# A change to a kernel

A Trainium2 kernel in raw Bass. Each change is traced through the code before it is run; then its result is given, and at the end why.

## The inputs

From the reference program:

~~~python
kernel_name = 'mk_hybrid_d2_jaxref_r8_7b93b3'
~~~

The reference program's inputs, by name, type and shape:

~~~text
L0_attn_a_inputs: float32 [1, 2048, 128]
L0_attn_a_ln1_scale: float32 [128]
L0_attn_a_ln1_bias: float32 [128]
L0_attn_a_wq: float32 [128, 16, 8]
L0_attn_a_wk: float32 [128, 16, 8]
L0_attn_a_wv: float32 [128, 16, 8]
L0_attn_a_wo: float32 [16, 8, 128]
L0_attn_a_ln2_scale: float32 [128]
L0_attn_a_ln2_bias: float32 [128]
L0_attn_a_w1: float32 [128, 512]
L0_attn_a_b1: float32 [512]
L0_attn_a_w2: float32 [512, 128]
L0_attn_a_b2: float32 [128]
L0_attn_b_Wq: float32 [128, 128]
L0_attn_b_Wk: float32 [128, 128]
L0_attn_b_Wv: float32 [128, 128]
L0_attn_b_Wo: float32 [128, 128]
L0_attn_b_rel: float32 [16, 129]
L0_attn_b_ln_gamma: float32 [128]
L0_attn_b_ln_beta: float32 [128]
L0_ffn_router_w: float32 [128, 16]
L0_ffn_wg_r: float32 [16, 128, 32]
L0_ffn_wu_r: float32 [16, 128, 32]
L0_ffn_wd_r: float32 [16, 32, 128]
L0_ffn_wg_s: float32 [2, 128, 64]
L0_ffn_wu_s: float32 [2, 128, 64]
L0_ffn_wd_s: float32 [2, 64, 128]
L1_attn_a_ln_gamma: float32 [128]
L1_attn_a_ln_beta: float32 [128]
L1_attn_a_w_qkv: float32 [128, 384]
L1_attn_a_w_out: float32 [128, 128]
L1_attn_a_qkscale: float32 []
L1_attn_b_W_qkv: float32 [384, 128]
L1_attn_b_W_o: float32 [128, 128]
L1_ffn_Wqkv: float32 [6, 128, 3072]
L1_ffn_q_scale: float32 [6, 64]
L1_ffn_k_scale: float32 [6, 64]
L1_ffn_Wo: float32 [6, 1024, 128]
L1_ffn_ln_g: float32 [6, 128]
L1_ffn_ln_b: float32 [6, 128]
L1_ffn_W1: float32 [6, 128, 682]
L1_ffn_b1: float32 [6, 682]
L1_ffn_W2: float32 [6, 341, 128]
L1_ffn_b2: float32 [6, 128]
~~~

## The kernel

This version passes the check below. Parts that the changes do not touch are left out, as marked.

~~~python
import itertools
from contextlib import ExitStack, contextmanager
import numpy as np
import concourse.bass as bass
from concourse import mybir
F32 = mybir.dt.float32
BF16 = mybir.dt.bfloat16
U32 = mybir.dt.uint32
ALU = mybir.AluOpType
ACT = mybir.ActivationFunctionType
AX = mybir.AxisListType
P = 128
T = 2048
NT = T // P
GW = 512
NG = T // GW
H = 16
DH = P // H
QUADS = H // 4
# ... lines 20 to 22 left out
LAYERS = 6
LH = 16
# ... lines 25 to 31 left out
PAD = WIN + 1
# ... lines 33 to 37 left out
def phase(nc, *names):
    with ExitStack() as ctx:
        sems = [ctx.enter_context(nc.semaphore(name=n, num=SEM_BASE + i)) for i, n in enumerate(names)]
        with nc.Block() as block:
            yield (block, *sems)
        nc.all_engine_barrier(sems_to_clear=range(SEM_BASE, SEM_BASE + len(names)))
def group(g):
    return slice(g * GW, (g + 1) * GW)
def load_constants(nc, pairs):
    with phase(nc, "loaded") as (block, loaded):
        @block.sync
        def _(sp):
            for dst, src in pairs:
                sp.dma_start(dst, src).then_inc(loaded, 16)
            sp.wait_ge(loaded, 16 * len(pairs))
def layer_norm(nc, c, src, dst, eps, gamma=None, beta=None, shift_from=None):
    with ExitStack() as ctx:
# ... lines 55 to 60 left out
        with phase(nc, "mean_ready", "centered", "squared", "var_ready", "log_ready", "rstd_ready",
# ... lines 62 to 65 left out
            def _(pe):
                def mean_of(g):
# ... lines 68 to 71 left out
                    pe.matmul(mean[:, g % 2, :], c.mean_w[:], src[:, group(g)],
                              start=True, stop=True).then_inc(mean_ready, 1)
                mean_of(0)
                for g in range(NG):
                    if g + 1 < NG:
# ... lines 77 to 90 left out
            def _(act):
                act.preload_act_table_set("natural_log_exp_and_others")
                for g in range(NG):
# ... lines 94 to 96 left out
                    act.activation(sq[:, g % 2, :], xc[:, group(g)], ACT.Square).then_inc(squared, 1)
                    if g >= 1:
                        rstd(act, g - 1)
                rstd(act, NG - 1)
            @block.vector
            def _(dve):
                def center(g):
# ... lines 104 to 106 left out
                    dve.tensor_tensor(xc[:, group(g)], src[:, group(g)], mean[:, g % 2, :],
                                      ALU.subtract).then_inc(centered, 1)
                if shift_from is not None:
                    for g in range(NG):
                        for rows, at in ((slice(0, HALF), PAD), (slice(HALF, P), PAD - 1)):
                            m = dve.tensor_copy(src[rows, group(g)], shift_from[rows, at + g * GW:at + (g + 1) * GW])
                        m.then_inc(taken, 1)
                center(0)
                for g in range(NG):
                    if g + 1 < NG:
# ... lines 117 to 119 left out
                    dve.tensor_tensor(dst[:, group(g)], xc[:, group(g)], rs[:, g % 2, :],
                                      ALU.mult).then_inc(normed, 1)
                    if gamma is not None:
                        dve.wait_ge(normed, g + 1)
                        dve.tensor_scalar(dst[:, group(g)], dst[:, group(g)], gamma, beta,
                                          ALU.mult, ALU.add).then_inc(scaled, 1)
def performer(nc, c, w, xn, ot):
    with ExitStack() as ctx:
        def sb(name, shape, dt=F32):
            return ctx.enter_context(on_chip(nc.sbuf_tensor, name, shape, dt))
# ... lines 130 to 144 left out
        with phase(nc, "init", "tile_in", "projected", "features", "kz_ready", "scored", "masked",
# ... lines 146 to 161 left out
            def _(pe):
                def tile(t):
# ... lines 164 to 177 left out
                    for q in range(QUADS):
# ... lines 179 to 192 left out
            def _(act):
                def tile(t):
                    act.wait_ge(attended, t + 1)
                    act.activation(ot[:, :, bass.ds(t * P, P)], o_ps[:].rearrange("p (q n) -> p q n", q=QUADS),
# ... lines 197 to 228 left out
def normalise_heads(nc, c, ot, at):
    with ExitStack() as ctx:
# ... lines 231 to 234 left out
        with phase(nc, "turned", "inverted", "divided", "back", "stored") as (
                block, turned, inverted, divided, back, stored):
            @block.tensor
            def _(pe):
                def turn(t):
                    if t >= 2:
                        pe.wait_ge(divided, t - 1)
                    for q in range(QUADS):
                        m = pe.transpose(tps[:, t % 2, q * P:(q + 1) * P], ot[:, q, t * P:(t + 1) * P], c.ident[:])
                    m.then_inc(turned, 1)
                turn(0)
                for t in range(NT):
                    if t + 1 < NT:
                        turn(t + 1)
# ... lines 249 to 266 left out
            def _(act):
                for g in range(NG):
                    act.wait_ge(back, 4 * g + 4)
                    act.activation(at[:, group(g)], aps[:, g % 2, :], ACT.Copy).then_inc(stored, 1)
def project_add(nc, w, src, dst, more):
    with ExitStack() as ctx:
        tmp = ctx.enter_context(on_chip(nc.sbuf_tensor, "pa_tmp", [P, T], F32))
        y = ctx.enter_context(on_chip(nc.psum_tensor, "pa_y", [P, NG, GW], F32))
        with phase(nc, "projected", "summed") as (block, projected, summed):
            @block.tensor
            def _(pe):
                for g in range(NG):
                    pe.matmul(y[:, g, :], w[:], src[:, group(g)], start=True, stop=True).then_inc(projected, 1)
            @block.vector
            def _(dve):
                n = 0
                for g in range(NG):
                    dve.wait_ge(projected, g + 1)
                    last = y[:, g, :]
                    for k, m in enumerate(more):
                        to = dst if k == len(more) - 1 else tmp
                        if k:
                            dve.wait_ge(summed, n)
                        dve.tensor_tensor(to[:, group(g)], last, m[:, group(g)], ALU.add).then_inc(summed, 1)
                        n += 1
                        last = to[:, group(g)]
def gelu_mlp(nc, c, w, xn, x1, x):
    with ExitStack() as ctx:
# ... lines 295 to 298 left out
        with phase(nc, "up", "gelu_done", "down", "biased", "summed") as (
                block, up, gelu_done, down, biased, summed):
            @block.tensor
            def _(pe):
                def first(g):
                    for j in range(4):
                        if g >= 1:
                            pe.wait_ge(gelu_done, 4 * g - 3 + j)
                        pe.matmul(hp[:, j, :], w.w1[:, j * P:(j + 1) * P], xn[:, group(g)],
                                  start=True, stop=True).then_inc(up, 1)
                first(0)
                for g in range(NG):
                    if g + 1 < NG:
# ... lines 312 to 320 left out
            def _(act):
                for g in range(NG):
# ... lines 323 to 329 left out
            def _(dve):
                for g in range(NG):
# ... lines 332 to 334 left out
                    dve.scalar_tensor_tensor(out=tmp[:], in0=yp[:, g % 2, :], scalar=c.v("a_b2"),
                                             in1=x1[:, group(g)], op0=ALU.add, op1=ALU.add).then_inc(biased, 1)
                    dve.wait_ge(biased, g + 1)
                    dve.tensor_tensor(x[:, group(g)], x[:, group(g)], tmp[:], ALU.add).then_inc(summed, 2)
def experts(nc, c, w, xn, x):
    with ExitStack() as ctx:
        def sb(name, shape, dt=F32):
            return ctx.enter_context(on_chip(nc.sbuf_tensor, name, shape, dt))
        comb_t = sb("moe_comb_t", [E, T])
        with ExitStack() as ctx2:
# ... lines 345 to 356 left out
            ct = ctx2.enter_context(on_chip(nc.psum_tensor, "moe_ct", [P, NG, GW], F32))
            with phase(nc, "routed", "shifted", "exps", "step", "comb_ready", "turned", "stored") as (
                    block, routed, shifted, exps, step, comb_ready, turned, stored):
# ... lines 360 to 369 left out
                def _(act):
# ... lines 371 to 373 left out
                    for g in range(NG):
                        act.activation(comb_t[:, group(g)], ct[0:E, g, :], ACT.Copy).then_inc(stored, 1)
                @block.vector
                def _(dve):
# ... lines 378 to 380 left out
                    def then(ins):
                        nonlocal n
                        n += 1
                        ins.then_inc(step, 1)
                        dve.wait_ge(step, n)
                    dve.wait_ge(routed, 1)
                    then(dve.tensor_reduce(st[:], lg[:], AX.X, ALU.max))
                    dve.tensor_tensor(pr[:], lg[:], spread(st[:, :, None]), ALU.subtract).then_inc(shifted, 1)
                    dve.wait_ge(exps, 1)
                    then(dve.tensor_reduce(st[:], pr[:], AX.X, ALU.add))
# ... lines 391 to 408 left out
        with ExitStack() as ctx3:
# ... lines 410 to 413 left out
            with phase(nc, "up_ready", "silu_done", "gated", "h_ready", "down", "summed") as (
                    block, up_ready, silu_done, gated, h_ready, down, summed):
                @block.tensor
                def _(pe):
                    def chunk(g, j):
# ... lines 419 to 423 left out
                        pe.matmul(gp[:, n % 2, :], wg, xn[:, group(g)], start=True, stop=True)
                        if j < 4:
                            pe.matmul(cp[:, n % 2, :], c.sel[:, j, :], comb_t[:, group(g)], start=True, stop=True)
                        pe.matmul(up[:, n % 2, :], wu, xn[:, group(g)], start=True, stop=True).then_inc(up_ready, 1)
# ... lines 428 to 435 left out
                    for g in range(NG):
# ... lines 437 to 440 left out
                    downs(NG - 1)
                @block.scalar
                def _(act):
                    for n in range(5 * NG):
# ... lines 445 to 448 left out
                def add_y(dve, g):
                    dve.wait_ge(down, g + 1)
                    dve.tensor_tensor(x[:, group(g)], yp[:, g % 2, :], x[:, group(g)], ALU.add).then_inc(summed, 1)
                @block.vector
                def _(dve):
                    for g in range(NG):
# ... lines 455 to 470 left out
                    add_y(dve, NG - 1)
def split_parts(nc, x, dram):
    with ExitStack() as ctx:
        parts = [ctx.enter_context(on_chip(nc.sbuf_tensor, f"sp_p{i}", [P, T], BF16)) for i in range(3)]
        rest = ctx.enter_context(on_chip(nc.sbuf_tensor, "sp_rest", [P, T], F32))
        with phase(nc, "rounded", "left", "stored") as (block, rounded, left, stored):
            @block.scalar
            def _(act):
                act.activation(parts[0][:], x[:], ACT.Copy).then_inc(rounded, 1)
                act.wait_ge(left, 1)
                act.activation(parts[1][:], rest[:], ACT.Copy).then_inc(rounded, 1)
            @block.vector
            def _(dve):
                dve.wait_ge(rounded, 1)
                dve.tensor_tensor(rest[:], x[:], parts[0][:], ALU.subtract).then_inc(left, 1)
                dve.wait_ge(left, 1)
                dve.wait_ge(rounded, 2)
                dve.tensor_tensor(parts[2][:], rest[:], parts[1][:], ALU.subtract).then_inc(left, 1)
            @block.sync
            def _(sp):
                sp.wait_ge(rounded, 1)
                sp.dma_start(dram[0], parts[0][:]).then_inc(stored, 16)
                sp.wait_ge(rounded, 2)
                sp.dma_start(dram[1], parts[1][:]).then_inc(stored, 16)
                sp.wait_ge(left, 2)
                sp.dma_start(dram[2], parts[2][:]).then_inc(stored, 16)
                sp.wait_ge(stored, 48)
def values(nc, wv, xn, v):
    with ExitStack() as ctx:
        vp = ctx.enter_context(on_chip(nc.psum_tensor, "va_ps", [P, NG, 4, P], F32))
        with phase(nc, "init", "projected", "stored") as (block, init, projected, stored):
            @block.tensor
            def _(pe):
                for t in range(NT):
                    m = pe.matmul(vp[:, t // 4, t % 4, :], xn[:, t * P:(t + 1) * P], wv[:], start=True, stop=True)
                    if t % 4 == 3:
                        m.then_inc(projected, 1)
            @block.gpsimd
            def _(pool):
                pool.memset(v[:], 1.0).then_inc(init, 1)
            @block.vector
            def _(dve):
                dve.wait_ge(init, 1)
                for g in range(NG):
                    dve.wait_ge(projected, g + 1)
                    dve.tensor_copy(v[:, 4 * g:4 * g + 4, 0:H * VW].rearrange("p t (h d) -> p t h d", h=H)[:, :, :, 0:DH],
                                    vp[:, g].rearrange("p t (h d) -> p t h d", h=H)).then_inc(stored, 1)
def near_tables(nc, c, io):
    n = 3 * P
    with ExitStack() as ctx:
        rel = ctx.enter_context(on_chip(nc.sbuf_tensor, "nt_rel", [H, 2, P + 1], F32))
        ext = ctx.enter_context(on_chip(nc.sbuf_tensor, "nt_ext", [H, 2, n], F32))
        rest = ctx.enter_context(on_chip(nc.sbuf_tensor, "nt_rest", [H, 2, n], F32))
        parts = ctx.enter_context(on_chip(nc.sbuf_tensor, "nt_parts", [H, 3, 2, n], BF16))
        with phase(nc, "loaded", "step", "stored") as (block, loaded, step, stored):
            @block.sync
            def _(sp):
                sp.dma_start(rel[:], io["rel"]).then_inc(loaded, 16)
                sp.wait_ge(step, 9)
                sp.dma_start(io["s_ext"].rearrange("a h k n -> h a k n"), parts[:]).then_inc(stored, 16)
                sp.wait_ge(stored, 16)
            @block.vector
            def _(dve):
                k = 0
                def then(ins):
                    nonlocal k
                    k += 1
                    ins.then_inc(step, 1)
                    dve.wait_ge(step, k)
                then(dve.memset(ext[:], 0.0))
                then(dve.memset(ext[:, 0, 0:P - 1], NEG))
                then(dve.memset(ext[:, 1, 2 * P:n], NEG))
                dve.wait_ge(loaded, 16)
                then(dve.tensor_scalar(ext[:, 0, P - 1:2 * P], rel[:, 0, :], rel[:, 0, P:P + 1], None, ALU.subtract))
                then(dve.tensor_scalar(ext[:, 1, P - 1:2 * P], rel[:, 1, :], rel[:, 0, P:P + 1], None, ALU.subtract))
                then(dve.tensor_copy(parts[:, 0], ext[:]))
                then(dve.tensor_tensor(rest[:], ext[:], parts[:, 0], ALU.subtract))
# ... lines 548 to 559 stand in the diff
        def sb(name, shape, dt=F32):
            return ctx.enter_context(on_chip(nc.sbuf_tensor, name, shape, dt))
        qs = sb("ca_q", [P, 2, 4, T], BF16)
# ... lines 563 to 572 stand in the diff
        a_ps = ctx.enter_context(on_chip(nc.psum_tensor, "ca_a", [P, 2, 2 * GW], F32))
# ... lines 574 to 584 stand in the diff
            def _(pool):
                pool.memset(qs[:].rearrange("p a h t -> p (a h t)").bitcast(F32), 0.0).then_inc(cleared, 1)
                pool.memset(ks[:].rearrange("p a h t -> p (a h t)").bitcast(F32), 0.0).then_inc(cleared, 1)
                pool.wait_ge(cleared, 2)
                pool.memset(ks[M_ROW:M_ROW + 3], 1.0).then_inc(cleared, 1)
            @block.sync
            def _(sp):
                def load(q):
                    for a in range(3):
                        for b in range(3):
                            r = (3 * a + b) * DH
                            for dst, src, part in ((qs, io["s_q"], a), (ks, io["s_k"], b)):
                                heads = src[part, q * 32:q * 32 + 32, :].rearrange("(h d) t -> d h t", h=4)
                                sp.dma_start(dst[r:r + DH, q % 2], heads).then_inc(loaded[q % 2], 16)
                    sp.dma_start(qs[M_ROW:M_ROW + 3, q % 2].rearrange("p h t -> p (h t)"),
                                 io["c_zero"]).then_inc(loaded[q % 2], 16)
                    if near:
                        e = io["s_ext"]
                        for h in range(4):
                            for part in range(3):
                                for k, dst in ((1, near_a), (0, near_b)):
# ... lines 606 to 625 stand in the diff
                    pe.wait_ge(loaded[q % 2], 16 * loads * (q // 2 + 1))
                def near_add(out, side, q, h, cols):
                    for k in range(n_near):
                        if near:
                            rhs = (near_a if side == "a" else near_b)[:, q % 2, h, k, cols]
                        else:
                            rhs = c.mask_a[:] if side == "a" else c.mask_b[:]
# ... lines 633 to 643 stand in the diff
                        at = a_ps[:, u % 2, lo - s * 2 * GW:hi - s * 2 * GW]
                        m = pe.matmul(at, qs[:, q % 2, h, i * P:(i + 1) * P], ks[:, q % 2, h, lo:hi],
                                      start=True, stop=True, skip_group_check=True)
                        first = max(lo, P * (i - 1 if near else i), 0)
                        if first < hi:
                            c0 = first - P * (i - 1)
# ... lines 650 to 664 stand in the diff
                    off = max(0, j - 4 * g) * P
                    pe.wait_ge(b_exp, 4 * s + 4)
                    if j == 0 and q * NG + g >= 2:
                        pe.wait_ge(o_stored, q * NG + g - 1)
                    for h in range(4):
                        m = pe.matmul(o_ps[32 * h:32 * h + 32, g % 2, off:GW],
                                      v[:, j, (4 * q + h) * VW:(4 * q + h) * VW + 32],
                                      pt[:, s % 3, h, off:GW], start=(j == 0), stop=(j == 4 * g + 3),
                                      skip_group_check=True)
                    m.then_inc(b_out, 1)
                def step_b(q, n, a_from, a_to):
                    g, j = STEPS_B[n]
                    off = max(0, j - 4 * g) * P
                    for h in range(4):
                        k = q * nb + 4 * n + h
                        if k >= 2:
                            pe.wait_ge(b_exp, k - 1)
                        m = pe.matmul(s_ps[:, k % 2, off:GW], ks[:, q % 2, h, j * P:(j + 1) * P],
                                      qs[:, q % 2, h, g * GW + off:(g + 1) * GW],
                                      start=True, stop=True, skip_group_check=True)
                        lo, hi = max(j, 4 * g), min(j + (2 if near else 1), 4 * g + 4)
                        if lo < hi:
                            m = near_add(s_ps[:, k % 2, lo * P - g * GW:hi * P - g * GW], "b", q, h,
# ... lines 688 to 713 stand in the diff
                for q in range(QUADS):
                    for n, (g, j) in enumerate(STEPS_B):
                        s = q * len(STEPS_B) + n
                        off = max(0, j - 4 * g) * P
                        if s >= 3:
                            act.wait_ge(b_out, s - 2)
                        for h in range(4):
                            k = 4 * s + h
                            act.wait_ge(b_scored, k + 1)
                            act.activation(pt[:, s % 3, h, off:GW], s_ps[:, k % 2, off:GW],
                                           ACT.Exp).then_inc(b_exp, 1)
# ... lines 725 to 773 stand in the diff
def turns_before(k):
    return 0 if isinstance(k, int) and k < 2 else (k - 2) * 10 + 4
def local_attention(nc, c, lw, xa, xb, prefetch):
    with ExitStack() as ctx:
        def sb(name, shape, dt=F32):
            return ctx.enter_context(on_chip(nc.sbuf_tensor, name, shape, dt))
        xs = sb("la_xs", [P, 2, KZ])
        raw = sb("la_raw", [P, CH, GW])
        sq = sb("la_sq", [P, 2, GW])
        tm = sb("la_tm", [P, 2, GW])
        rp = sb("la_rp", [P, 2, CH, GW])
        ss = sb("la_ss", [P, 2 * LH])
        lg = sb("la_lg", [P, 2 * LH])
        rn = sb("la_rn", [P, 2 * LH])
        qt = sb("la_qt", [P, LH // 2, P])
        kz = sb("la_kz", [P, 2, LH, KZ])
        mx = sb("la_mx", [P, LH])
        pw = sb("la_p", [P, LH, KEYS])
        pts = sb("la_pts", [KEYS, LH, P])
        vx = sb("la_vx", [KEYS, 2, 2, LH, KEYS])
        rec = sb("la_rec", [P, LH])
        otok = sb("la_otok", [P, INNER])
        ots = sb("la_ots", [P, LH // 2, P])
        proj = ctx.enter_context(on_chip(nc.psum_tensor, "la_proj", [P, 2, GW], F32))
        ring = ctx.enter_context(on_chip(nc.psum_tensor, "la_ring", [P, 2, GW], F32))
        so = ctx.enter_context(on_chip(nc.psum_tensor, "la_so", [P, 4, GW], F32))
        so_heads = so[:, :, 0:4 * KEYS].rearrange("p b (j n) -> p b j n", j=4)
        y_ps = so[:, 3, 4 * KEYS:GW]
        def heads(a):
            return a.rearrange("p (b j) n -> p b j n", b=2)
        with phase(nc, "init", "xs_ready", "projected", "raw_ready", "sq_ready",
                   "scaled_cos", "scaled_sin", "rotated", "squares_summed", "clamped", "logged",
                   "norms_ready", "normed", "turned", "q0_stored", "q1_stored", "k_even_stored",
                   "k_odd_stored", "w_stored", "o_stored",
                   "k_before", "scored", "max_ready", "shifted", "weights_ready", "values_ready",
                   "weighted", "inverted", "out_ready", "y_ready", "y_added", "scaled_tables",
                   "fetched") as (
                block, init, xs_ready, projected, raw_ready, sq_ready, scaled_cos,
                scaled_sin, rotated, squares_summed, clamped, logged, norms_ready, normed, turned,
                q0_stored, q1_stored, k_even_stored, k_odd_stored, w_stored, o_stored, k_before, scored, max_ready, shifted,
                weights_ready, values_ready, weighted, inverted, out_ready, y_ready, y_added,
                scaled_tables, fetched):
            @block.sync
            def _(sp):
                n = prefetch(sp, fetched)
                sp.wait_ge(fetched, 16 * n)
            def pipeline(eng, step):
                step(0, 0, True, False, False)
                step(1, 1, True, True, False)
                step(2, 0, True, True, True)
                step(3, 1, True, True, True)
                with eng.Fori(4, NT - 1, 2) as k:
                    step(k, 0, True, True, True)
                    step(k + 1, 1, True, True, True)
                step(NT, 0, False, True, True)
                step(NT + 1, 1, False, False, True)
            def since(k, n):
                return not isinstance(k, int) or k >= n
            @block.tensor
            def _(pe):
                def step(k, par, a, b, c_):
                    kb, pb, kc, pc = k - 1, 1 - par, k - 2, par
                    def project(i):
                        if not a:
                            return
# ... lines 839 to 881 left out
                    def score(half_heads):
# ... lines 883 to 887 left out
                        for i in (2 * half_heads, 2 * half_heads + 1):
                            pe.matmul(so[:, i, 0:4 * KEYS], c.ident_b[:], mask[:], start=True, stop=False,
# ... lines 890 to 941 left out
                    if c_:
                        if b:
                            pe.wait_ge(shifted, kb * 2 + 2)
                        pe.wait_ge(o_stored, kc * 2 + 2)
# ... lines 946 to 950 left out
                pipeline(pe, step)
            @block.scalar
            def _(act):
                def step(k, par, a, b, c_):
# ... lines 955 to 986 left out
                    def exponentials(half_heads):
# ... lines 988 to 990 left out
                        part = pw[:, 8 * half_heads:8 * half_heads + 8, :]
                        act.activation(part, part, ACT.Exp).then_inc(weights_ready, 1)
# ... lines 993 to 1015 left out
                    if c_:
                        for i in range(2):
# ... lines 1018 to 1020 left out
                            act.activation(ots[:, 4 * i:4 * i + 4, :],
                                           ring[:, i, :].rearrange("p (j n) -> p j n", j=4),
                                           ACT.Copy).then_inc(o_stored, 1)
# ... lines 1024 to 1037 left out
                pipeline(act, step)
            @block.vector
            def _(dve):
                def add_y(kc):
                    dve.wait_ge(y_ready, kc + 1)
                    at = bass.ds(kc * P + PAD, P)
                    dve.tensor_tensor(xb[:, at], y_ps, xa[:, at], ALU.add).then_inc(y_added, 1)
                def step(k, par, a, b, c_):
                    kb, pb, kc, pc = k - 1, 1 - par, k - 2, par
                    t0 = turns_before(k)
                    def rotate(i):
# ... lines 1049 to 1061 left out
                        dve.tensor_reduce(ss[:, 8 * i:8 * i + 8],
                                          sq[:, i % 2, :].rearrange("p (h d) -> p h d", h=8),
                                          AX.X, ALU.add).then_inc(squares_summed, 1)
# ... lines 1065 to 1080 left out
                    def shift(half_heads):
# ... lines 1082 to 1087 left out
                        dve.tensor_reduce(mx[:, eight].rearrange("p (b j) -> p b j", b=2), so_heads[:, banks], AX.X,
                                          ALU.max).then_inc(max_ready, 1)
                        dve.wait_ge(max_ready, n)
                        dve.tensor_tensor(heads(pw[:, eight]), so_heads[:, banks],
                                          heads(mx[:, eight, None].to_broadcast([P, 8, KEYS])),
                                          ALU.subtract).then_inc(shifted, 1)
# ... lines 1094 to 1129 left out
                pipeline(dve, step)
                add_y(NT - 1)
            @block.gpsimd
            def _(pool):
# ... lines 1134 to 1137 left out
                def step(k, par, a, b, c_):
# ... lines 1139 to 1181 left out
                pipeline(pool, step)
def local_ffn(nc, c, lw, xn, xb, xa, prefetch):
    with ExitStack() as ctx:
        def sb(name, shape):
            return ctx.enter_context(on_chip(nc.sbuf_tensor, name, shape, F32))
# ... lines 1187 to 1191 left out
        with phase(nc, "up", "gelu_done", "h_ready", "down", "added", "fetched") as (
                block, up, gelu_done, h_ready, down, added, fetched):
            @block.sync
            def _(sp):
                n = prefetch(sp, fetched)
                sp.wait_ge(fetched, 16 * n)
            @block.tensor
            def _(pe):
                def chunk(g, j):
# ... lines 1201 to 1204 left out
                    pe.matmul(gp[0:m, n % 2, :], lw.w1[:, FF + j * P:FF + j * P + m], xn[:, group(g)],
                              start=True, stop=True)
                    pe.matmul(ap[0:m, n % 2, :], lw.w1[:, j * P:j * P + m], xn[:, group(g)],
# ... lines 1208 to 1216 left out
                for g in range(NG):
# ... lines 1218 to 1221 left out
                downs(NG - 1)
            @block.scalar
            def _(act):
                for n in range(3 * NG):
# ... lines 1226 to 1232 left out
            def _(dve):
# ... lines 1234 to 1238 left out
                for g in range(NG):
# ... lines 1240 to 1249 left out
                add_y(NG - 1)
def project_qk(nc, c, kind, w, xn, qk):
    n = 2 * NG
    scale = float(1 / np.sqrt(np.float32(DH)))
    with ExitStack() as ctx:
        def sb(name, shape):
            return ctx.enter_context(on_chip(nc.sbuf_tensor, name, shape, F32))
# ... lines 1257 to 1263 left out
        with phase(nc, "projected", "step", "done", "squared", "summed", "clamped", "logged", "norm_ready") as (
                block, projected, step, done, squared, summed, clamped, logged, norm_ready):
            @block.tensor
            def _(pe):
                for u in range(n):
                    x, g = divmod(u, NG)
                    if u >= 2:
                        pe.wait_ge(done, u - 1)
                    m = pe.matmul(own[:, u % 2, :], w[:, x * P:(x + 1) * P], xn[:, group(g)], start=True, stop=True)
                    if kind != "plain":
                        m = pe.matmul(other[:, u % 2, :], w[:, (2 + x) * P:(3 + x) * P], xn[:, group(g)],
                                      start=True, stop=True)
                    m.then_inc(projected, 1)
                    if kind == "channel":
# ... lines 1278 to 1281 left out
            def _(act):
                if kind != "channel":
                    return
                act.preload_act_table_set("natural_log_exp_and_others")
                for u in range(n):
                    act.wait_ge(step, 2 * u + 2)
                    act.activation(t2[:, u % 2, :], qk[:, u // NG, group(u % NG)], ACT.Square).then_inc(squared, 1)
# ... lines 1289 to 1294 left out
            def _(dve):
                for u in range(n):
                    x, g = divmod(u, NG)
                    to = qk[:, x, group(g)]
                    dve.wait_ge(projected, u + 1)
                    if kind == "plain":
                        dve.tensor_scalar(to, own[:, u % 2, :], scale if x == 0 else 1.0, None,
                                          ALU.mult).then_inc(done, 1)
                        continue
                    if kind == "channel":
                        dve.tensor_scalar(t1[:, u % 2, :], other[:, u % 2, :], c.v("ch_sin"), None,
                                          ALU.mult).then_inc(step, 1)
                        dve.wait_ge(step, 2 * u + 1)
                        dve.scalar_tensor_tensor(out=to, in0=own[:, u % 2, :], scalar=c.v("ch_cos"),
                                                 in1=t1[:, u % 2, :], op0=ALU.mult, op1=ALU.add).then_inc(step, 1)
# ... lines 1310 to 1313 left out
                        dve.scalar_tensor_tensor(out=to, in0=to, scalar=c.qkscale[:, 0:1] if x == 0 else 1.0,
                                                 in1=t4[:, u % 2, :], op0=ALU.mult, op1=ALU.mult).then_inc(done, 1)
                        continue
                    dve.tensor_tensor(t1[:, u % 2, :], own[:, u % 2, :], c.rope_cos[:, group(g)], ALU.mult).then_inc(step, 1)
                    dve.tensor_tensor(t2[:, u % 2, :], other[:, u % 2, :], c.rope_sin[:, group(g)], ALU.mult).then_inc(step, 1)
                    dve.wait_ge(step, 3 * u + 2)
                    dve.tensor_tensor(t3[:, u % 2, :], t1[:, u % 2, :], t2[:, u % 2, :], ALU.add).then_inc(step, 1)
                    dve.wait_ge(step, 3 * u + 3)
                    dve.tensor_scalar(to, t3[:, u % 2, :], scale if x == 0 else 1.0, None, ALU.mult).then_inc(done, 1)
def add_into(nc, x, y):
    with phase(nc, "added") as (block, added):
# ... lines 1325 to 1333 left out
def build(nc, io, out, part):
    root = ExitStack()
    with root:
# ... lines 1337 to 1341 left out
        c.ident_b = keep("ident_b", [P, P], BF16)
# ... lines 1343 to 1346 left out
        def v(name, j=0):
            if name in VECTORS:
                i = VECTORS.index(name) + j
                return c.vecs[:, i:i + 1]
            i = SHAPE_VECTORS.index(name)
            return c.svecs[:, i:i + 1]
        c.v = v
        load_constants(nc, [(x[:], io["tokens"]), (c.ident[:], io["c_ident"]), (c.ident_b[:], io["c_ident_b"]), (c.flip_b[:], io["c_flip_b"]),
                            (c.mean_w[:], io["c_mean"]), (c.vecs[:], io["vecs"]), (c.svecs[:], io["c_svecs"])])
        def performer_layer():
            with ExitStack() as ctx:
# ... lines 1358 to 1362 left out
                at = keep("s1_at", [P, T], ctx=ctx)
                w.wo = keep("s1_wo", [P, P], ctx=ctx)
                with ExitStack() as ctx2:
                    ot = keep("s1_ot", [P, QUADS, T], ctx=ctx2)
# ... lines 1367 to 1375 left out
                    normalise_heads(nc, c, ot, at)
                project_add(nc, w.wo, at, u, [u])
# ... lines 1378 to 1400 left out
        def attention(kind, gamma, beta, w_qk, w_v, w_o, residual):
            with ExitStack() as ctx:
# ... lines 1403 to 1407 left out
                with ExitStack() as ctx2:
# ... lines 1409 to 1415 left out
                    loads = [(wqk[:], io[w_qk]), (wv[:], io[w_v]), (wo[:], io[w_o])]
                    if kind == "channel":
                        c.head_ones = keep("head_ones", [P, P], ctx=ctx2)
                        c.qkscale = keep("qkscale", [P, 1], ctx=ctx2)
                        loads += [(c.head_ones[:], io["c_head_ones"]),
                                  (c.qkscale[:], io["c_scale"])]
                    if kind == "position":
                        c.rope_cos = keep("rope_cos", [P, T], ctx=ctx2)
                        c.rope_sin = keep("rope_sin", [P, T], ctx=ctx2)
                        loads += [(c.rope_cos[:], io["c_rope_cos"]), (c.rope_sin[:], io["c_rope_sin"])]
                    load_constants(nc, loads)
                    project_qk(nc, c, kind, wqk, xn, qk)
# ... lines 1428 to 1430 left out
                if kind == "plain":
                    near_tables(nc, c, io)
                with ExitStack() as ctx2:
                    ot = keep("s3_ot", [P, QUADS, T], ctx=ctx2)
                    with ExitStack() as ctx3:
                        if kind != "plain":
# ... lines 1437 to 1439 left out
                        causal_attention(nc, c, io, vv, ot, kind == "plain")
                    at = keep("s3_at", [P, T], ctx=ctx2)
                    normalise_heads(nc, c, ot, at)
                    project_add(nc, wo, at, x, [x, u] if residual else [x])
        def local_layers():
            with ExitStack() as ctx:
# ... lines 1446 to 1460 left out
                def fetch(pairs):
                    def start(sp, sem):
                        for dst, src in pairs:
                            sp.dma_start(dst, src).then_inc(sem, 16)
# ... lines 1465 to 1468 left out
                with phase(nc, "copied", "cleared") as (block, copied, cleared):
                    @block.gpsimd
                    def _(pool):
                        for b in (xa, xb):
                            pool.memset(b[:, 0:PAD], 0.0).then_inc(cleared, 1)
                            pool.memset(b[:, PAD + T:], 0.0).then_inc(cleared, 1)
# ... lines 1475 to 1495 left out
        for stage in stages[part]:
            stage()
        with phase(nc, "stored") as (block, stored):
            @block.sync
            def _(sp):
                sp.dma_start(out, x[:]).then_inc(stored, 16)
                sp.wait_ge(stored, 16)
# ... lines 1503 to 1561 left out
def lay_out(a):
# ... lines 1563 to 1600 left out
    qs, ks = r["L1_ffn_q_scale"], r["L1_ffn_k_scale"]
    def swap(s):
        return np.concatenate([s[:, LD // 2:], s[:, :LD // 2]], 1)
    scales = np.stack([qs, swap(qs), ks, swap(ks)], 1).reshape(LAYERS, 1, 4 * LD)
# ... lines 1605 to 1610 left out
    for half in range(2):
        part = np.zeros((LAYERS, 3 * P), np.float32)
        part[:, :FF] = r["L1_ffn_b1"][:, half * FF:(half + 1) * FF]
        b[:, 3 * half:3 * half + 3] = part.reshape(LAYERS, 3, P)
# ... lines 1615 to 1617 left out
def program(nc, arrays, part=slice(None)):
    io = {}
    for name, a in arrays.items():
        io[name] = nc.dram_tensor(name, a.shape, mybir.dt.from_np(a.dtype), kind="ExternalInput").ap()
    io["s_q"] = nc.dram_tensor("s_q", (3, P, T), BF16, kind="Internal").ap()
    io["s_k"] = nc.dram_tensor("s_k", (3, P, T), BF16, kind="Internal").ap()
    io["s_ext"] = nc.dram_tensor("s_ext", (3, H, 2, 3 * P), BF16, kind="Internal").ap()
    out = nc.dram_tensor("out", (P, T), F32, kind="ExternalOutput").ap()
    build(nc, io, out, part)
# ... lines 1627 to 1634 left out
~~~

## The check

Each version is built for the chip and then run in the instruction-level simulator with its race detector on. The run must end, and the outputs must be finite and agree with the reference within bounds. A version can fail by a data race, a semaphore race, a deadlock, NaN or inf, wrong values, a read of memory that it has not written, or a refusal by the build. The simulator fills memory that was never written with NaN and refuses most reads of bytes that still belong to an earlier tile.

## Change 1, to the kernel above

~~~diff
--- before.py
+++ after.py
@@ -548,12 +548,30 @@
                 then(dve.tensor_copy(parts[:, 1], rest[:]))
                 then(dve.tensor_tensor(parts[:, 2], rest[:], parts[:, 1], ALU.subtract))
 M_ROW = 96
-UNITS_A = [(h, i, s) for h in range(4) for i in range(NT) for s in range(1 + (i >= 8))]
 STEPS_B = [(g, j) for g in range(NG) for j in range(4 * g + 4)]
-START_A = 4
-def units_at(step):
-    return min(len(UNITS_A), max(0, step + 1 - START_A) * len(UNITS_A) // (len(STEPS_B) - START_A - 2) + 1
-               if step >= START_A else 0)
+def scan_events():
+    events = []
+    for q in range(QUADS):
+        for g in range(NG):
+            blocks = [("block", q, g, h, i, s) for i in range(4 * g, 4 * g + 4) for h in range(4)
+                      for s in range(1 + (i >= 8))]
+            if events:
+                blocks.insert(2, ("turn",) + turn)
+            events += blocks
+            turn = (q, g)
+    return events + [("turn",) + turn]
+EVENTS = scan_events()
+def scan_schedule(lead=4, most=3):
+    steps = QUADS * len(STEPS_B)
+    done = []
+    for n in range(steps):
+        q, m = divmod(min(n + lead, steps - 1), len(STEPS_B))
+        done.append(EVENTS.index(("turn", q, STEPS_B[m][0])) + 1)
+    for n in range(steps - 2, -1, -1):
+        done[n] = max(done[n], done[n + 1] - most)
+    return done
+EVENTS_BY = scan_schedule()
+EVENTS_FIRST = EVENTS_BY[0]
 def causal_attention(nc, c, io, v, ot, near):
     n_near = 3 if near else 1
     with ExitStack() as ctx:
@@ -563,10 +581,10 @@
         ks = sb("ca_k", [P, 2, 4, T], BF16)
         pt = sb("ca_p", [P, 3, 4, GW])
         mx = sb("ca_mx", [P, 4, NT, 2])
-        negm = sb("ca_negm", [P, 4 * NT])
-        rest = sb("ca_rest", [P, 4 * NT])
-        mp = sb("ca_mp", [P, 3, 4 * NT], BF16)
-        mt = sb("ca_mt", [4 * NT, 3, P], BF16)
+        negm = sb("ca_negm", [P, 4, 4])
+        rest = sb("ca_rest", [P, 4, 4])
+        mp = sb("ca_mp", [P, 3, 4, 4], BF16)
+        mt = sb("ca_mt", [4, 2, 3, GW], BF16)
         if near:
             near_a = sb("ca_near_a", [P, 2, 4, 3, 2 * P], BF16)
             near_b = sb("ca_near_b", [P, 2, 4, 3, 2 * P], BF16)
@@ -574,11 +592,10 @@
         s_ps = ctx.enter_context(on_chip(nc.psum_tensor, "ca_s", [P, 2, GW], F32))
         o_ps = ctx.enter_context(on_chip(nc.psum_tensor, "ca_o", [P, 2, GW], F32))
         loads = 18 + 1 + (24 if near else 0)
-        with phase(nc, "cleared", "loaded_even", "loaded_odd", "a_scored", "a_reduced", "combined",
-                   "m_turned", "mt_ready", "m_placed", "b_scored", "b_exp", "b_out",
+        with phase(nc, "cleared", "loaded_even", "loaded_odd", "event_ready", "event_done", "combined",
+                   "m_placed", "b_scored", "b_exp", "b_out",
                    "o_stored", "mstep", "mx_cleared") as (
-                block, cleared, loaded_even, loaded_odd, a_scored, a_reduced, combined, m_turned,
-                mt_ready, m_placed, b_scored, b_exp, b_out, o_stored, mstep, mx_cleared):
+                block, cleared, loaded_even, loaded_odd, event_ready, event_done, combined, m_placed, b_scored, b_exp, b_out, o_stored, mstep, mx_cleared):
             loaded = (loaded_even, loaded_odd)
             nb = 4 * len(STEPS_B)
             @block.gpsimd
@@ -606,20 +623,22 @@
                                     row = e[part, 4 * q + h, k, 0:2 * P]
                                     skew = bass.AP(row.tensor, row.offset, [[1, P], [1, 2 * P]])
                                     sp.dma_start(dst[:, q % 2, h, part, :], skew).then_inc(loaded[q % 2], 16)
-                def place(q):
-                    sp.wait_ge(mt_ready, q + 1)
+                def place(q, g):
+                    n = q * NG + g
+                    sp.wait_ge(event_done, EVENTS.index(("turn", q, g)) + 1)
+                    sp.wait_ge(loaded[q % 2], 16 * loads * (q // 2 + 1))
                     for part in range(3):
-                        sp.dma_start(qs[M_ROW + part:M_ROW + part + 1, q % 2].rearrange("o h (i n) -> o (h i) n", n=P),
-                                     mt[:, part, :]).then_inc(m_placed, 16)
+                        sp.dma_start(qs[M_ROW + part:M_ROW + part + 1, q % 2, :, group(g)],
+                                     mt[:, n % 2, part, :]).then_inc(m_placed, 16)
                 sp.wait_ge(cleared, 3)
                 load(0)
-                load(1)
-                place(0)
-                for q in range(1, QUADS):
-                    place(q)
-                    if q + 1 < QUADS:
-                        sp.wait_ge(b_out, q * len(STEPS_B))
-                        load(q + 1)
+                for q in range(QUADS):
+                    for g in range(NG):
+                        if g == 2 and q + 1 < QUADS:
+                            if q:
+                                sp.wait_ge(b_out, q * len(STEPS_B))
+                            load(q + 1)
+                        place(q, g)
             @block.tensor
             def _(pe):
                 def wait_loaded(q):
@@ -633,11 +652,22 @@
                         m = pe.matmul(out, (c.flip_b if near else c.ident_b)[:], rhs, start=False,
                                       stop=True, skip_group_check=True)
                     return m
-                def unit_a(q, n):
-                    h, i, s = UNITS_A[n]
-                    u = q * len(UNITS_A) + n
+                def event(u):
                     if u >= 2:
-                        pe.wait_ge(a_reduced, u - 1)
+                        pe.wait_ge(event_done, u - 1)
+                    kind, q, g, *block_of = EVENTS[u]
+                    if kind == "turn":
+                        pe.wait_ge(combined, q * NG + g + 1)
+                        for part in range(3):
+                            for i in range(4):
+                                at = part * GW + i * P
+                                m = pe.transpose(a_ps[0:4, u % 2, :].bitcast(BF16)[:, at:at + P],
+                                                 mp[:, part, :, i], c.ident_b[:])
+                        m.then_inc(event_ready, 1)
+                        return
+                    h, i, s = block_of
+                    if g == 0 and h == 0 and i == 0:
+                        wait_loaded(q)
                     end = min(P * (i + 1), (s + 1) * 2 * GW)
                     for lo in range(s * 2 * GW, end, GW):
                         hi = min(lo + GW, end)
@@ -650,15 +680,7 @@
                             cols = slice(c0, c0 + hi - first)
                             out = a_ps[:, u % 2, first - s * 2 * GW:hi - s * 2 * GW]
                             m = near_add(out, "a", q, h, cols)
-                    m.then_inc(a_scored, 1)
-                def turn_m(q):
-                    u = (q + 1) * len(UNITS_A) - 1
-                    pe.wait_ge(combined, q + 1)
-                    pe.wait_ge(a_reduced, u + 1)
-                    for part in range(3):
-                        m = pe.transpose(a_ps[0:4 * NT, 0, :].bitcast(BF16)[:, part * P:(part + 1) * P],
-                                         mp[:, part, :], c.ident_b[:])
-                    m.then_inc(m_turned, 1)
+                    m.then_inc(event_ready, 1)
                 def outputs(q, n):
                     g, j = STEPS_B[n]
                     s = q * len(STEPS_B) + n
@@ -688,26 +710,20 @@
                                          slice((lo - j) * P, (hi - j) * P))
                         m.then_inc(b_scored, 1)
                         for x in range(a_from + (a_to - a_from) * h // 4, a_from + (a_to - a_from) * (h + 1) // 4):
-                            unit_a(q + 1, x)
+                            event(x)
                         if h == 1 and n:
                             outputs(q, n - 1)
                 pe.wait_ge(cleared, 3)
-                wait_loaded(0)
-                for n in range(len(UNITS_A)):
-                    unit_a(0, n)
-                turn_m(0)
+                for u in range(EVENTS_FIRST):
+                    event(u)
+                done = EVENTS_FIRST
                 for q in range(QUADS):
-                    pe.wait_ge(m_placed, 48 * (q + 1))
-                    done = 0
-                    for n in range(len(STEPS_B)):
-                        to = units_at(n) if q + 1 < QUADS else 0
-                        if to and not done:
-                            wait_loaded(q + 1)
+                    for n, (g, j) in enumerate(STEPS_B):
+                        to = EVENTS_BY[q * len(STEPS_B) + n]
+                        if j == 0:
+                            pe.wait_ge(m_placed, 48 * (q * NG + g + 1))
                         step_b(q, n, done, to)
                         done = to
-                    if q + 1 < QUADS:
-                        assert done == len(UNITS_A)
-                        turn_m(q + 1)
                     outputs(q, len(STEPS_B) - 1)
             @block.scalar
             def _(act):
@@ -725,49 +741,51 @@
             @block.vector
             def _(dve):
                 dve.memset(mx[:], -3e38).then_inc(mx_cleared, 1)
-                def reduce_a(q, n):
-                    h, i, s = UNITS_A[n]
-                    u = q * len(UNITS_A) + n
+                def event(u):
+                    kind, q, g, *block_of = EVENTS[u]
+                    dve.wait_ge(event_ready, u + 1)
+                    if kind == "turn":
+                        n = q * NG + g
+                        if n >= 2:
+                            dve.wait_ge(m_placed, 48 * (n - 1))
+                        dve.tensor_copy(mt[:, n % 2], a_ps[0:4, u % 2, :].bitcast(BF16)[:, 0:3 * GW]
+                                        .rearrange("r (a n) -> r a n", a=3)).then_inc(event_done, 1)
+                        return
+                    h, i, s = block_of
                     width = min(P * (i + 1), (s + 1) * 2 * GW) - s * 2 * GW
-                    dve.wait_ge(a_scored, u + 1)
                     if u == 0:
                         dve.wait_ge(mx_cleared, 1)
                     dve.tensor_reduce(mx[:, h, i, s:s + 1], a_ps[:, u % 2, 0:width], AX.X,
-                                      ALU.max).then_inc(a_reduced, 1)
-                def combine(q):
-                    dve.wait_ge(a_reduced, (q + 1) * len(UNITS_A))
-                    dve.tensor_reduce(negm[:], mx[:].rearrange("p h i s -> p (h i) s"), AX.X, ALU.max,
+                                      ALU.max).then_inc(event_done, 1)
+                    if i % 4 == 3 and h == 3 and s == int(i >= 8):
+                        combine(u, q, g)
+                def combine(u, q, g):
+                    n = q * NG + g
+                    dve.wait_ge(event_done, u + 1)
+                    dve.tensor_reduce(negm[:], mx[:, :, 4 * g:4 * g + 4, :], AX.X, ALU.max,
                                       negate=True).then_inc(mstep, 1)
-                    dve.wait_ge(mstep, 4 * q + 1)
-                    dve.tensor_copy(mp[:, 0, :], negm[:]).then_inc(mstep, 1)
-                    dve.wait_ge(mstep, 4 * q + 2)
-                    dve.tensor_tensor(rest[:], negm[:], mp[:, 0, :], ALU.subtract).then_inc(mstep, 1)
-                    dve.wait_ge(mstep, 4 * q + 3)
-                    dve.tensor_copy(mp[:, 1, :], rest[:]).then_inc(mstep, 1)
-                    dve.wait_ge(mstep, 4 * q + 4)
-                    dve.tensor_tensor(mp[:, 2, :], rest[:], mp[:, 1, :], ALU.subtract).then_inc(combined, 1)
-                    dve.wait_ge(m_turned, q + 1)
-                    if q:
-                        dve.wait_ge(m_placed, 48 * q)
-                    dve.tensor_copy(mt[:], a_ps[0:4 * NT, 0, :].bitcast(BF16)[:, 0:3 * P]
-                                    .rearrange("r (a n) -> r a n", a=3)).then_inc(mt_ready, 1)
+                    dve.wait_ge(mstep, 4 * n + 1)
+                    dve.tensor_copy(mp[:, 0], negm[:]).then_inc(mstep, 1)
+                    dve.wait_ge(mstep, 4 * n + 2)
+                    dve.tensor_tensor(rest[:], negm[:], mp[:, 0], ALU.subtract).then_inc(mstep, 1)
+                    dve.wait_ge(mstep, 4 * n + 3)
+                    dve.tensor_copy(mp[:, 1], rest[:]).then_inc(mstep, 1)
+                    dve.wait_ge(mstep, 4 * n + 4)
+                    dve.tensor_tensor(mp[:, 2], rest[:], mp[:, 1], ALU.subtract).then_inc(combined, 1)
                 def store_o(q, g):
                     dve.wait_ge(b_out, q * len(STEPS_B) + sum(4 * x + 4 for x in range(g + 1)))
                     dve.tensor_copy(ot[:, q, group(g)], o_ps[:, g % 2, :]).then_inc(o_stored, 1)
-                for n in range(len(UNITS_A)):
-                    reduce_a(0, n)
-                combine(0)
+                for u in range(EVENTS_FIRST):
+                    event(u)
+                done = EVENTS_FIRST
                 for q in range(QUADS):
-                    done = 0
                     for n, (g, j) in enumerate(STEPS_B):
-                        to = units_at(n) if q + 1 < QUADS else 0
+                        to = EVENTS_BY[q * len(STEPS_B) + n]
                         for x in range(done, to):
-                            reduce_a(q + 1, x)
+                            event(x)
                         done = to
                         if g and j == 1:
                             store_o(q, g - 1)
-                    if q + 1 < QUADS:
-                        combine(q + 1)
                     store_o(q, NG - 1)
 CH = 4
 KZ = WIN + P
~~~

### Trace

1. The diff in order, without judgement.
   - Hunk 1: `UNITS_A`/`units_at` give way to `EVENTS` (blocks and "turn" entries) and `EVENTS_BY`.
   - Hunk 2: `negm`, `rest`, `mp` shrink to 4x4 per partition; `mt` becomes `[4, 2, 3, GW]` bf16, with two slots.
   - Hunk 3: `event_ready`/`event_done` replace `a_scored`, `a_reduced`, `m_turned`, `mt_ready`.
   - Hunk 4: `place(q, g)` issues three DMAs per group on `m_placed`; `load(q + 1)` moves to `g == 2`.
   - Hunks 5 to 7 (TensorE): `event(u)` covers blocks and turns in `a_ps` slot `u % 2`; `m_placed` is waited per group at `j == 0`.
   - Hunk 8 (VectorE): `event(u)`, per-group `combine`, and a turn copy into `mt[:, n % 2]`.

2. Event numbers. Each q has 16+16+32+32 = 96 blocks, and a turn sits after two blocks of the following group. Group (0,0) is 0..15. Turn (0,0) is event 18, turn (0,1) is 35, turn (0,2) is 68, turn (0,3) is 101, and each q adds 100. The final turn (3,3) is 399, so the total is 400 = 384 + 16.

3. The schedule. `len(STEPS_B)` is 40, with groups starting at steps 0, 4, 12 and 24. With lead 4 the raw values of q=0 are 36 (steps 0..7), 69 (8..19), 102 (20..35) and 119 (36..39). The backward pass with `most=3` gives 99 at step 19, 69 at step 9, 66 at step 7 and 45 at step 0. So `EVENTS_FIRST` is 45, and turns 18 and 35 both precede the first step on TensorE and VectorE. Step 39 gives 142, from 145 at step 40. For q=3 the list reaches 400 at local step 20. Every turn is emitted before the step that needs it: turn 68 lies within the 75 events done by step 11, and turn 101 within the 102 done by step 23.

4. Does `a_ps` reuse collide? `pe.wait_ge(event_done, u - 1)` means the reader of event u-2 has finished, so slot `u % 2` is free. A slot is 4 KiB, two banks. Neighbouring slots hold different banks, so reading one while filling the other does not collide. Closed by that wait.

5. Are the transposes legal? `mp[:, part, :, i]` is `[128, 4]` at step 4, and the output is 128 bf16 at `part * GW + i * P`. The largest end is 1024+384+128 = 1536 of 2048 elements. Each piece is 256 bytes, starts on a word boundary and stays within one bank. The Trainium skill's PSUM page says a 2-byte transpose writes pairs as words, and unit step with even runs lands correctly. The VectorE copy reads 3072 bytes as `[4, 3, 512]`, matching `mt[:, n % 2]`. Row h and column i*128+p match `qs[..., h, group(g)]`.

6. Does `combine` see complete data? The last block of a group has `i % 4 == 3`, `h == 3`, `s == int(i >= 8)`, and `dve.wait_ge(event_done, u + 1)` follows its reduce. For i < 8 the s=1 entries hold the -3e38 memset. `mstep` rises four times per n, and the waits 4n+1..4n+4 match. Overwriting `mp` or `rest` in the next combine comes after VectorE has waited for the turn's `event_ready`, which itself follows `combined`. Closed.

7. Can block reads meet the placed rows? A block of group g reads only `qs[..., i * P:(i + 1) * P]` in its own group. Place writes those columns after the turn's `event_done`, hence after those matmuls. `sp.wait_ge(loaded[q % 2], ...)` orders the `c_zero` load before the place. Closed.

8. Does the moved load deadlock? SP at q=1, g=2 waits `b_out >= 40`, which TensorE reaches at the end of q=0. Before that TensorE has issued events up to 141, needing load(1) and places up to (0,3): turn 118 (n=4) needs 144, turn 135 (n=5) needs 192. Those places are issued in q=0. Blocks 199 and 200 need load(2) only at q=1 step 20. For the last load, q=2 waits `b_out >= 80` similarly. Place (1,2) is needed at q=1 step 12, after `b_out` has reached 40. `store_o` still waits on outputs issued earlier on TensorE. No cycle appears.

9. Can a wait on `m_placed` be met by the wrong increments? Each place adds 3 x 16 = 48, on one semaphore. `place` waits `event_done` and `loaded`, never `m_placed`. The VectorE turn copy has `if n >= 2: dve.wait_ge(m_placed, 48 * (n - 1))`, which covers places 0..n-2 only. As far as these waits go, place n-1 may still be in flight when place n starts.

10. First trip by hand. Turn 18 completes, and SP issues place (0,0), three DMAs. Turn 35 has n=1, so VectorE does not wait on `m_placed`; `event_done` reaches 36 and SP issues place (0,1). Six DMAs can now be outstanding, worth 96. TensorE waits `m_placed >= 48` before step 0, after having issued turn 35 itself. Nothing stops place (0,1) from supplying part of that 48. VectorE's turn 68 also waits for 48.

11. Does queue order close it? Both places go out on SP, but the Trainium skill's DMA page says completion is not FIFO per issuing engine. It also warns that two DMAs in flight sharing one semaphore can let a wait pass before the earlier one has landed, and calls for one semaphore per in-flight slot. The loads have `loaded_even`/`loaded_odd`; `m_placed` is single while `mt` has two slots. The replaced code waited `m_placed, 48 * q` before each `mt` copy, keeping one place in flight. That serialisation is gone.

12. A middle trip: at step 4, `m_placed >= 96` is waited with events up to 54 issued, so turn 68 has not been issued and only places 0 and 1 can count. At step 12, 144 is waited with events up to 75 issued; turn 101 is still ahead. The overlap is thus certain in structure at the wait for 48 on TensorE. If 48 is met early, a step may read `qs[M_ROW]` before it is placed.

13. Space: `mt` grows from 768 to 6144 bytes per partition while `negm`, `rest` and `mp` shrink by several hundred bytes. The total cannot be formed, because other allocations are left out.

14. Weighing. Indices, shapes, PSUM slots and deadlock conditions all close. The open fault is the shared `m_placed` with two places in flight, present on every schedule because turn 35 precedes the wait for 48 in TensorE's own order. Values may well come out right in a timed run, since 17 events separate the two places. A detector that judges by ordering should report the wait that different increments can meet. The forecast is a semaphore race, with a smaller chance that the detector treats one queue's increments as ordered and the version passes.

Verdict before the run: it fails with a semaphore race (chance of passing: 30 in 100).

### Result

The version failed with a semaphore race.

~~~text
SemaphoreRace: PE (I-2737) waits for semaphore $116 m_placed >= 48, which can be met by SP (I-2254) (incremented it to 16), SP (I-2255) (incremented it to 32), SP (I-2256) (incremented it to 48) and also by SP (I-2259) (incremented it to 64), SP (I-2260) (incremented it to 80), SP (I-2261) (incremented it to 96): on hardware the wait may pass after either.
~~~

## Trying a fix

Steps 9 to 11 found this fault: the wait for 48 should count place (0,0), I-2254 to I-2256, but I-2259 to I-2261 of place (0,1) can meet it. `place` must wait for earlier placements; one SP wait protects both TensorE's and VectorE's waits.

~~~diff
--- before.py
+++ after.py
@@ -627,4 +627,6 @@
                     n = q * NG + g
                     sp.wait_ge(event_done, EVENTS.index(("turn", q, g)) + 1)
+                    if n:
+                        sp.wait_ge(m_placed, 48 * n)
                     sp.wait_ge(loaded[q % 2], 16 * loads * (q // 2 + 1))
                     for part in range(3):
~~~

Place n now starts only after SP has seen 48 * n, so its increments are ordered after all those counted by waits for 48 * n. The counts stay at 48 per place, and no space is added. The new wait needs only DMAs already issued, so it adds no cycle with `b_out`, `event_done` or `loaded`. The remaining risk is a fault in the new event pipeline that the first error hid. Chance of passing: 87 in 100.

The patched version passed the check.

The run confirms that the one SP wait removes the semaphore race in the simulator; the patched version was not run on a chip. The patch cures the fault but adds more order than needed: places n-1 and n can no longer be in flight together. VectorE can still fill one `mt` slot while the other is being read. A semaphore per slot, in the manner of `loaded_even` and `loaded_odd`, would be another place to mend.

## Why change 1 failed

The Trainium skill's DMA page gives the rule: completion is not FIFO per issuing engine, and where two DMAs in flight share a semaphore, a wait for the earlier one's total can pass on the later one's increments. The three DMAs of one place may share `m_placed`, since the wait is for all 48. Where DMAs in flight share a semaphore, as here, an increment that a wait does not count is safe only when it is ordered after the wait or after the increments that it counts. Before the change, `dve.wait_ge(m_placed, 48 * q)` stood before `mt_ready`, which kept one place in flight.

On a chip. By that page's engine count, an outer dim of 4 gives k at most 4, so each DMA posts 12 at once; six post 72, past 48 before data need land (not run). TensorE may then read unplaced `qs` rows, and the values could be wrong.

The trace in hindsight. Steps 9 to 11 decided it.

Step 1 gives `mp` the wrong shape: it holds three 4x4 parts per partition, not one. Nothing later rests on it. Step 12 miscounts twice. "events up to 54 issued" is wrong: 54 events have been issued by then, 0 to 53. "events up to 75 issued" likewise should end at 74. Neither moves the conclusion, since turns 68 and 101 still lie ahead.

The result settles step 14's doubt whether one queue's increments count as ordered: the checker does not order them. The patched version, which adds only a wait on `m_placed`, passed. That settles the space doubt of step 13, which rested on left-out allocations, and the deadlock question of step 8 for the simulator.

To carry over. When a change lets a DMA's transfers overlap, for example by a second slot for its source buffer, recount how many DMAs can be in flight on its completion semaphore. A wait for an earlier transfer's total is unsafe if a later one's increments on that semaphore are ordered neither after the wait nor after the increments that it counts.
